# Transformer block: attention, top-2 experts, sigmoid-gated low-rank channel mixing

A Trainium2 kernel in Tile, and a series of changes to it. Each change is traced through the code, then its result is given.

`Plan` collects steps with a time each, and `plan.run()` sorts them and issues each step's instructions in that order, so attention, the two expert stages and `channels` are interleaved. In `channels`, 32 units (four batches times eight channel pairs) pass through `factors`, `gates`, `shuffle`, `sums`, `turned_sums` and `back`. Matmuls accumulate in PSUM, ScalarE and VectorE evacuate them, GpSimd works on SBUF tiles, and the 16 DMAs in `shuffle` move 32-partition blocks from `blocks` into `turned`. Precision is kept by writing a value as an F32R high part plus an F32R remainder. Semaphores and slot waits are generated from tracked accesses, and each pool gives a tag `bufs` slots, a slot being released once every accessor of its tile has finished.

## The inputs

The reference program's inputs, by name, type and shape:

~~~text
L0_attn_a_x: float32 [4, 1024, 128]
L0_attn_a_Wk: float32 [128, 128]
L0_attn_a_Wq: float32 [128, 128]
L0_attn_a_Wv: float32 [128, 128]
L0_attn_a_Wo: float32 [128, 128]
L0_attn_a_bo: float32 [128]
L0_attn_a_kln_w: float32 [8]
L0_attn_a_kln_b: float32 [8]
L0_attn_a_qln_w: float32 [8]
L0_attn_a_qln_b: float32 [8]
L0_attn_b_ternary_factor_u: float32 [1024, 128]
L0_attn_b_ternary_factor_v: float32 [1024, 128]
L0_ffn_ln1_g: float32 [128]
L0_ffn_ln1_b: float32 [128]
L0_ffn_attn_w: float32 [128, 128]
L0_ffn_ln2_g: float32 [128]
L0_ffn_ln2_b: float32 [128]
L0_ffn_gate_w: float32 [8, 128]
L0_ffn_gate_proj: float32 [8, 512, 128]
L0_ffn_up_proj: float32 [8, 512, 128]
L0_ffn_down_proj: float32 [8, 128, 512]
~~~

## The kernel

This version passes the check below. Parts that the changes do not touch are left out, as marked.

~~~python
import math
from contextlib import ExitStack
import concourse.bass as bass
import concourse.tile as tile
from concourse import mybir
from concourse._compat import with_exitstack
from concourse.masks import make_identity
F32 = mybir.dt.float32
F32R = mybir.dt.float32r
BF16 = mybir.dt.bfloat16
I32 = mybir.dt.int32
U32 = mybir.dt.uint32
AF = mybir.ActivationFunctionType
ALU = mybir.AluOpType
AX = mybir.AxisListType
PSUM = bass.MemoryType.PSUM
DRAM = bass.MemoryType.DRAM
P = 128
EPS = 1e-5
MASKED = -1e30
B, T, E = 4, 1024, 128
NT = T // P
H, D = 16, 8
HS = 4
HP = 32
C, R = 16, 64
NPAIR = C // 2
SCALE = 0.03125
NE, INTER = 8, 512
NFC = INTER // P
TOP = 2
GB = 2
GT = GB * NT
SLOTS = GT * TOP + NE - 1
CH = 512
TC = CH // P
HL = 4
LATE = 5
class Plan:
    def __init__(self):
        self.events, self.streams = [], []
    def spread(self, start, end, costs, steps):
        if isinstance(costs, int):
            costs = [1] * costs
        self.streams.append(steps)
        done, pace = 0, (end - start) / sum(costs)
        for c in costs:
            self.events.append((start + (done + c / 2) * pace, len(self.events), steps))
            done += c
    def at(self, time, what):
        def once():
            yield what
        self.spread(time, time, 1, once())
    def run(self):
        for _, _, steps in sorted(self.events, key=lambda e: e[:2]):
            next(steps)()
        for steps in self.streams:
            assert next(steps, None) is None
# ... lines 59 to 86 left out
):
    nc = tc.nc
    plan = Plan()
    const = ctx.enter_context(tc.tile_pool(name="const", bufs=1))
    ps_m = ctx.enter_context(tc.tile_pool(name="ps_m", bufs=1, space=PSUM))
    xs = const.tile([P, B * NT, E], F32, name="xs")
# ... lines 93 to 96 left out
    wqkv = const.tile([P, 3, E], F32, name="wqkv")
    for n, w in enumerate((wq, wk, wv)):
        nc.scalar.dma_start(out=wqkv[:, n, :], in_=w)
    hw_in = const.tile([P, 2, D], F32, name="hw_in")
    hb_in = const.tile([P, 2, D], F32, name="hb_in")
# ... lines 102 to 107 left out
    wo_sb = const.tile([P, E], F32, name="wo_sb")
    nc.sync.dma_start(out=wo_sb, in_=wo)
    bo_sb = const.tile([P, E], F32, name="bo_sb")
    nc.sync.dma_start(out=bo_sb, in_=bo.partition_broadcast(P))
    lnp = const.tile([P, 4], F32, name="lnp")
    for n, v in enumerate((ln1_g, ln1_b, ln2_g, ln2_b)):
        nc.sync.dma_start(out=lnp[:, n : n + 1], in_=v.unsqueeze(1))
    aw_sb = const.tile([P, E], F32, name="aw_sb")
    nc.sync.dma_start(out=aw_sb, in_=attn_wT)
    gw_sb = const.tile([P, NE], F32, name="gw_sb")
    nc.sync.dma_start(out=gw_sb, in_=gate_wT)
    ident = const.tile([P, P], F32, name="ident")
    make_identity(nc, ident)
    ident_r = const.tile([P, P], F32R, name="ident_r")
    nc.vector.tensor_copy(ident_r, ident)
    ident16 = const.tile([P, P], BF16, name="ident16")
    nc.vector.tensor_copy(ident16, ident)
    mask16 = const.tile([P, P], BF16, name="mask16")
# ... lines 126 to 135 left out
    rank = const.tile([P, NE], F32, name="rank")
    ones16 = const.tile([P, P], BF16, name="ones16")
    above = const.tile([P, P], BF16, name="above")
    steps_1 = const.tile([P, P], F32, name="steps_1")
    steps_p = const.tile([P, SLOTS + 1], F32, name="steps_p")
    lane = const.tile([P, 1], F32, name="lane")
    tile_of = const.tile([P, GT * TOP], F32, name="tile_of")
    base_e = const.tile([P, TC], F32, name="base_e")
    neg_half = const.tile([P, 1], F32, name="neg_half")
# ... lines 145 to 171 left out
    def pools_from(*specs):
        stack = ExitStack()
        got = [
            stack.enter_context(
                tc.tile_pool(name=n, bufs=bufs, space=space, side=side, reuse_waits="tile")
                if space is not None
                else tc.tile_pool(name=n, bufs=bufs, side=side, reuse_waits="tile")
            )
            for n, bufs, space, side in specs
        ]
        return got, stack.close
    def split(hi, lo, src):
        nc.vector.tensor_copy(hi, src)
        nc.vector.tensor_tensor(lo, src, hi.bitcast(F32), ALU.subtract)
    def inv_std(dst, var):
        nc.vector.tensor_scalar_add(dst, var, EPS)
        half = neg_half
        for k in range(1, len(dst.shape) - 1):
            half = half.unsqueeze(k)
        nc.gpsimd.tensor_tensor(dst, dst, half.to_broadcast(list(dst.shape)), ALU.pow)
    def layer_norm(dst, src, apply=None):
        n = src.shape[1]
        st = ln.tile([P, NT, 6], F32, name="ln_st")
        mv = ln.tile([P, NT, 2], F32, name="ln_mv")
        rs = ln.tile([P, NT], F32, name="ln_rs")
# ... lines 197 to 210 left out
    def turned(src, half, evacuate, pool=None):
        first = src(half * TC)
        r = first.dtype == F32R
        ps = (pool or ps_m).tile([P, CH], first.dtype, name="ps_tr", tag="misc")
        for k in range(TC):
            t = src(half * TC + k)
            nc.tensor.transpose(ps[:, k * P : (k + 1) * P], t, ident_r if r else ident)
        evacuate(slice(half * CH, (half + 1) * CH), ps.bitcast(F32) if r else ps)
    HALVES = range(NT // TC)
    ln = ctx.enter_context(tc.tile_pool(name="ln", bufs=2))
    def attention():
# ... lines 222 to 232 left out
        hw = one.tile([P, 2, H, D], F32, name="hw")
        hb = one.tile([P, 2, H, D], F32, name="hb")
# ... lines 235 to 237 left out
        for n in range(2):
            w = wqkv[:, n, :].rearrange("p (h d) -> p h d", d=D)
            mean = one.tile([P, H], F32, name="w_mean")
# ... lines 241 to 243 left out
        qps = [r_one.tile([P, NT, HS, HP], F32R, name=f"pad_q{n}") for n in range(2)]
        kps = [r_one.tile([P, NT, HS, HP], F32R, name=f"pad_k{n}") for n in range(2)]
        vps = [one.tile([P, NT, HS, HP], F32, name=f"pad_v{n}") for n in range(2)]
        kzs = [
            [p.tile([P, T], F32R, name=f"kz{n}{g}") for g in range(HS)]
# ... lines 249 to 257 left out
        def project(b):
            qkv = qkvs[b] = r_two.tile([P, NT, 3 * E], F32, name="qkv")
            def norm(half):
                lo = b * NT + half * TC
                layer_norm(xn, xs[:, lo : lo + TC, :], nc.gpsimd if b else None)
            def product(t):
                ps = ps_m.tile([P, CH], F32, name="ps_qkv", tag="misc")
                nc.tensor.matmul(
                    ps[:, : 3 * E],
                    nT[:, t % TC * P : (t % TC + 1) * P],
                    wqkv.rearrange("p n e -> p (n e)"),
                    start=True,
                    stop=True,
                )
                nc.scalar.copy(qkv[:, t, :], ps[:, : 3 * E])
                sq = r_two.tile([P, 2 * H, D], F32, name="h_sq")
                nc.scalar.activation(sq, ps[:, : 2 * E].rearrange("p (g d) -> p g d", d=D), AF.Square)
                nc.vector.tensor_reduce(rs[:, t], sq, AX.X, ALU.add)
            def root():
                nc.vector.tensor_scalar(rs, rs, 1.0 / D, EPS, op0=ALU.mult, op1=ALU.add)
                nc.vector.reciprocal(rs, rs)
                nc.scalar.activation(rs, rs, AF.Sqrt)
            def heads(lo, n):
                g = 2 * H
                flat = qkv[:, lo : lo + n, : 2 * E]
                qk = flat.rearrange("p t (g d) -> p t g d", d=D)
                eng = nc.gpsimd if b else nc.vector
                nc.vector.tensor_tensor(
                    qk, qk, rs[:, lo : lo + n].unsqueeze(3).to_broadcast([P, n, g, D]), ALU.mult
                )
                for w, op in ((hw, ALU.mult), (hb, ALU.add)):
                    w = w.rearrange("p n h d -> p (n h d)").unsqueeze(1)
                    eng.tensor_tensor(flat, flat, w.to_broadcast([P, n, 2 * E]), op)
            rs = r_one.tile([P, NT, 2 * H], F32, name="h_rs")
            for half in HALVES:
                xn = r_two.tile([P, TC, E], F32, name="xn")
                nT = r_two.tile([P, CH], F32, name="nT")
# ... lines 295 to 305 left out
        def own(n, which):
            b, s = units[n]
            c0 = which * E + s * HS * D
            return qkvs[b][:, :, c0 : c0 + HS * D].rearrange("p t (g d) -> p t g d", d=D)
        def fill(n):
            qp, kp = qps[n % 2], kps[n % 2]
            def block(pad, k):
                return pad[:, :, :, k * D : (k + 1) * D]
            split(block(kp, 0), block(kp, 1), own(n, 1))
            nc.gpsimd.tensor_copy(block(kp, 2), block(kp, 0).bitcast(F32))
            split(block(qp, 0), block(qp, 2), own(n, 0))
            nc.gpsimd.tensor_copy(block(qp, 1), block(qp, 0).bitcast(F32))
            nc.gpsimd.memset(qp[:, :, :, 3 * D : 3 * D + 2].bitcast(F32), 0.0)
        def fill_values(n):
            nc.gpsimd.tensor_copy(vps[n % 2][:, :, :, :D], own(n, 2))
        def head_set(n):
            kz, qp, kp = kzs[n % 2], qps[n % 2], kps[n % 2]
            kT = r_one.tile([P, T], F32R, name="kT")
            qT = r_one.tile([P, T], F32R, name="qT")
            qmT = two.tile([P, T], F32R, name="qmT")
            mx = two.tile([P, NT, HS, 2], F32, name="mx")
            neg = two.tile([P, NT, HS], F32, name="neg")
            sets[n] = (kz, qmT)
            def turn(pad, half, evacuate):
                turned(lambda t: pad[:, t].rearrange("p g d -> p (g d)"), half, evacuate)
            def apart(half, g):
                r, c = slice(g * HP, (g + 1) * HP), slice(half * CH, (half + 1) * CH)
                nc.scalar.copy(kz[g][r, c], kT[r, c].bitcast(F32))
            def maxima(i, pair, c0, cw, diagonal):
                for g in (2 * pair, 2 * pair + 1):
                    ps = ps_mx.tile([P, CH], F32, name="ps_max")
# ... lines 337 to 348 left out
            def finish(half):
                tiles = slice(half * TC, (half + 1) * TC)
                m = mx[:, tiles, :, 0]
                if half:
                    nc.vector.tensor_tensor(m, m, mx[:, tiles, :, 1], ALU.max)
                nc.vector.tensor_scalar_mul(neg[:, tiles], m, -1.0)
                split(qp[:, tiles, :, 3 * D], qp[:, tiles, :, 3 * D + 1], neg[:, tiles])
# ... lines 356 to 358 left out
            for half in HALVES:
                for g in range(HS):
                    yield lambda: apart(half, g)
            for half in HALVES:
                for i in range(half * TC, (half + 1) * TC):
                    w = (i + 1) * P
# ... lines 365 to 368 left out
                yield lambda: finish(half)
                yield lambda: turn(qp, half, lambda c, ps: nc.vector.tensor_copy(qmT[:, c], ps))
        late, avs = [], {}
        def weigh(n):
            b, s = units[n]
            if s == 0:
                outs[b] = two.tile([P, NT, E], F32, name="o_tok")
            def scores(c, j, pair):
# ... lines 377 to 379 left out
                ex = exps.tile([P, 2, CH], F32, name="ex")
                for i in range(2):
                    ps = ps_sc.tile([P, CH], F32, name="ps_s")
                    nc.tensor.matmul(
                        ps[:, off:],
                        kz[2 * pair + i][:, j * P : (j + 1) * P],
                        qmT[:, c * CH + off : (c + 1) * CH],
                        start=True,
                        stop=not diagonal,
                    )
                    if diagonal:
                        nc.tensor.matmul(
                            ps[:, off : off + P], mask16, ident16, start=False, stop=True
                        )
                    nc.scalar.activation(ex[:, i, off:], ps[:, off:], AF.Exp)
                late.append((n, c, j, pair, off, ex))
                if pair and len(late) > 3:
                    values()
            for c in HALVES:
                for j in range(TC * (c + 1)):
                    for pair in range(2):
                        yield lambda: scores(c, j, pair)
        def values():
            pairs = [late.pop(0) for _ in range(2)]
            n, c, j, _, off, _ = pairs[0]
            if (n, c) not in avs:
                avs[n, c] = ps_av.tile([P, CH], F32, name="ps_av")
# ... lines 407 to 416 left out
        def divide(n, c):
            b, s = units[n]
            av = two.tile([P, CH], F32, name="av_sb")
            nc.scalar.copy(av, avs.pop((n, c)))
            def scaled(_, ps):
                pv = ps.rearrange("p (t g d) -> p t g d", t=TC, d=HP)
                rc = two.tile([P, TC, HS], F32, name="rc")
                nc.vector.reciprocal(rc, pv[:, :, :, D])
                nc.vector.tensor_tensor(
                    outs[b][:, c * TC : (c + 1) * TC, s * HS * D : (s + 1) * HS * D].rearrange(
                        "p t (g d) -> p t g d", d=D
                    ),
                    pv[:, :, :, :D],
                    rc.unsqueeze(3).to_broadcast([P, TC, HS, D]),
                    ALU.mult,
                )
            turned(lambda t: av[:, t * P : (t + 1) * P], 0, scaled)
        def project_out(b):
            oT = one.tile([P, T], F32, name="oT")
            def product(half):
                ps = ps_m.tile([P, TC, E], F32, name="ps_y", tag="misc")
                for k in range(TC):
                    t = half * TC + k
                    nc.tensor.matmul(
                        ps[:, k, :], oT[:, t * P : (t + 1) * P], wo_sb, start=True, stop=True
                    )
                y = two.tile([P, TC, E], F32, name="y")
                nc.vector.tensor_tensor(
                    y, ps, bo_sb.unsqueeze(1).to_broadcast([P, TC, E]), ALU.add
                )
                t0 = b * NT + half * TC
                xt = xs[:, t0 : t0 + TC, :]
                nc.gpsimd.tensor_tensor(xt, xt, y, ALU.add)
            for half in HALVES:
                yield lambda: turned(
                    lambda t: outs[b][:, t, :], half, lambda c, ps: nc.scalar.copy(oT[:, c], ps)
                )
                yield lambda: product(half)
        set_costs = [300] * 4 + [100] * 8
        for i in range(NT):
            widths = [min(CH, (i + 1) * P - c0) for c0 in range(0, (i + 1) * P, CH)]
            set_costs += [w + 80 for w in widths for _ in range(2)]
            set_costs += [400] * 2 if i % TC == TC - 1 else []
        weigh_costs = [
            CH - max(0, j * P - c * CH) + 60
            for c in HALVES
            for j in range(TC * (c + 1))
            for _ in range(2)
        ]
        for b in range(B):
            plan.spread(4 * b - 3.9, 4 * b - 1.9, 17, project(b))
            plan.spread(4 * b + 4.1, 4 * b + 4.3, 4, project_out(b))
        for n in range(end):
            plan.at(n - 1.3, lambda n=n: fill(n))
            plan.at(n - 0.9, lambda n=n: fill_values(n))
            plan.spread(n - 0.98, n - 0.1, set_costs, head_set(n))
            plan.spread(n, n + 1, weigh_costs, weigh(n))
        plan.at(end - 1 + 0.001, close_prep)
        def rest():
            while late:
                values()
        plan.at(end + 0.05, rest)
        plan.at(end + 0.35, lambda: (close_ps(), close_main()))
    mo = ctx.enter_context(tc.tile_pool(name="mo", bufs=1))
    mo2 = ctx.enter_context(tc.tile_pool(name="mo2", bufs=2))
    mo4 = ctx.enter_context(tc.tile_pool(name="mo4", bufs=4))
    dram = ctx.enter_context(tc.tile_pool(name="dram", bufs=2, space=DRAM))
    def experts(start, ready, opens, side, last):
        groups, held = {}, {}
        def group(g):
            if g not in groups:
                groups[g] = dict(
                    tokens=dram.tile([GT * P, E], F32, name="tokens"),
                    outs=dram.tile([SLOTS * P, E], F32, name="outs"),
                    chosen=mo2.tile([P, GT, TOP, NE], BF16, name="chosen"),
                    shares=mo2.tile([P, GT, TOP], F32, name="shares"),
                    slot=mo2.tile([P, GT * TOP], U32, name="slot"),
                    token=mo2.tile([P, SLOTS], U32, name="token"),
                    expert=mo2.tile([1, SLOTS], I32, name="expert"),
                )
            return groups[g]
        def load():
            (w,), held["close_lo"] = pools_from(("m_lo", 1, None, side))
            w_lo = held["lo"] = w.tile([P, NE, 2, INTER], F32R, name="w_lo")
            def one(e):
                for k, src in enumerate((gate_projT, up_projT)):
                    nc.sync.dma_start(out=w_lo[:, e, k, :].bitcast(F32), in_=src[:, e])
            for e in range(NE):
                yield lambda: one(e)
        def halve():
            (w,), held["close_hi"] = pools_from(("m_hi", 1, None, side))
            w_hi = held["hi"] = w.tile([P, NE, 2, INTER], F32R, name="w_hi")
            w_lo = held["lo"]
            def one(e):
                raw = w_lo[:, e].bitcast(F32)
                nc.scalar.copy(w_hi[:, e], raw)
                nc.vector.tensor_tensor(w_lo[:, e], raw, w_hi[:, e].bitcast(F32), ALU.subtract)
            for e in range(NE):
                yield lambda: one(e)
        def open_feed():
            (wdp, two), close = pools_from(("m_wd", 1, None, side), ("m_2", 2, None, side))
            (ps_gu, ps_1), close_ps = pools_from(
                ("m_gu", 2, PSUM, "left"), ("m_ps", 1, PSUM, "left")
            )
            wd = wdp.tile([P, NE, NFC, E], F32, name="wd")
            nc.sync.dma_start(out=wd, in_=down_projT)
            held.update(wd=wd, two=two, ps_gu=ps_gu, ps_1=ps_1)
            held["close_feed"] = lambda: (
                close_ps(),
# ... lines 526 to 529 left out
        def route(b, half):
# ... lines 531 to 534 left out
            h = mo.tile([P, TC, E], F32, name="h", tag="w0")
            nrm = mo.tile([P, TC, E], F32, name="nrm", tag="w1")
            l1T = mo.tile([P, CH], F32, name="l1T", tag="w2")
            tT = mo.tile([P, CH], F32, name="tT", tag="w3")
            def turn(dst, n):
                turned(
                    lambda t: nrm[:, t, :],
                    0,
                    lambda c, ps: nc.scalar.activation(
                        dst,
                        ps,
                        AF.Identity,
                        scale=lnp[:, n : n + 1],
                        bias=lnp[:, n + 1 : n + 2],
                    ),
                )
            def mix():
                ps = ps_m.tile([P, TC, E], F32, name="ps_mix", tag="misc")
                for k in range(TC):
                    nc.tensor.matmul(
                        ps[:, k, :], l1T[:, k * P : (k + 1) * P], aw_sb, start=True, stop=True
                    )
                nc.vector.tensor_tensor(h, h, ps, ALU.add)
                nc.gpsimd.tensor_tensor(xb, xb, h, ALU.add)
            def second():
                layer_norm(nrm, h)
                nc.scalar.dma_start(
                    out=gr["tokens"].rearrange("(t p) e -> p t e", p=P)[:, tiles, :], in_=nrm
                )
            def choose():
                ps = ps_m.tile([P, TC, NE], F32, name="ps_lg", tag="misc")
                for t in range(TC):
                    nc.tensor.matmul(
                        ps[:, t, :], tT[:, t * P : (t + 1) * P], gw_sb, start=True, stop=True
                    )
                lg = mo.tile([P, TC, NE], F32, name="lg")
# ... lines 571 to 573 left out
                def top(n):
                    m = mo.tile([P, TC], F32, name=f"top_m{n}")
                    r = mo.tile([P, TC], F32, name="top_r")
                    o = mo.tile(full, F32, name="top_o")
                    nc.vector.tensor_reduce(m, lg, AX.X, ALU.max)
                    nc.vector.tensor_tensor(o, lg, m.unsqueeze(2).to_broadcast(full), ALU.is_equal)
                    nc.vector.tensor_tensor(o, o, rb, ALU.mult)
                    nc.vector.tensor_reduce(r, o, AX.X, ALU.max)
                    c = gr["chosen"][:, tiles, n, :]
                    nc.vector.tensor_tensor(c, rb, r.unsqueeze(2).to_broadcast(full), ALU.is_equal)
                    return m, c
                m1, o1 = top(0)
                nc.vector.scalar_tensor_tensor(lg, o1, MASKED, lg, op0=ALU.mult, op1=ALU.add)
                m2, _ = top(1)
                nc.vector.tensor_tensor(m2, m2, m1, ALU.subtract)
                nc.gpsimd.tensor_tensor(m2, base_e, m2, ALU.pow)
                nc.vector.tensor_scalar_add(m1, m2, 1.0)
                w = gr["shares"][:, tiles]
# ... lines 592 to 594 left out
            yield lambda: layer_norm(nrm, h)
            yield lambda: turn(l1T, 0)
            yield mix
            yield second
            yield lambda: turn(tT, 2)
            yield choose
        def place(g):
# ... lines 602 to 605 left out
            pos = mo.tile([P, n], F32, name="pos")
            table = mo.tile([P, 2, SLOTS], F32, name="table")
            def sums():
                at = mo.tile([P, n, NE], F32, name="at", tag="w0")
                ps = ps_m.tile([P, 2, n, NE], F32, name="ps_pl", tag="misc")
                for k, m in enumerate((above, ones16)):
                    nc.tensor.matmul(
                        ps[:, k].rearrange("p n e -> p (n e)"), m, flat, start=True, stop=True
                    )
                tot = mo.tile([P, n, NE], F32, name="pl_tot", tag="w1")
                run = [mo.tile([P, n, NE], F32, name=f"pl_run{k}", tag=f"w{k + 2}") for k in range(2)]
# ... lines 617 to 624 left out
                tiles = mo.tile([P, NE], F32, name="pl_tiles")
                more = mo.tile([P, NE, GT], F32, name="pl_more")
# ... lines 627 to 634 left out
                ends = [mo.tile([P, NE], F32, name=f"pl_end{k}") for k in range(2)]
# ... lines 636 to 641 left out
                base = mo.tile([P, NE], F32, name="pl_base")
                nc.vector.tensor_tensor(base, end, tiles, ALU.subtract)
                nc.vector.tensor_scalar_mul(base, base, float(P))
                nc.vector.tensor_tensor(at, at, have, ALU.add)
                nc.vector.tensor_tensor(at, at, tot, ALU.subtract)
                nc.vector.tensor_tensor(
                    at, at, base.unsqueeze(1).to_broadcast([P, n, NE]), ALU.add
# ... lines 649 to 653 left out
                past = mo.tile(full, F32, name="pl_past", tag="w2")
                which = mo.tile([1, SLOTS], F32, name="pl_which")
# ... lines 656 to 664 left out
            def rows(lo, m):
                cols = slice(lo, lo + m)
                full = [P, m, SLOTS + 1]
                ge = mo.tile(full, F32, name="pl_ge", tag="w0")
                row = mo.tile([P, m], F32, name="pl_row")
                oh_p = mo.tile([P, m, P], BF16, name="oh_p", tag="w1")
                oh_t = mo.tile([P, m, 2, SLOTS], BF16, name="oh_t", tag="w2")
# ... lines 672 to 681 left out
                hot = oh_t[:, :, 1, :]
                nc.vector.tensor_tensor(hot, ge[:, :, :SLOTS], ge[:, :, 1:], ALU.subtract)
                nc.vector.tensor_tensor(
                    oh_t[:, :, 0, :],
# ... lines 686 to 697 left out
                ps = ps_m.tile([P, 2, SLOTS], F32, name="ps_tb", tag="misc")
# ... lines 699 to 706 left out
                if lo:
                    nc.vector.tensor_tensor(table, table, ps, ALU.add)
                else:
                    nc.vector.tensor_copy(table, ps)
                if lo + m == n:
# ... lines 712 to 719 left out
        def feed(g):
            gr = group(g)
            got, xT, hid, hT = {}, {}, {}, {}
            def gather(j):
                got[j] = mo4.tile([P, E], F32, name="got", tag="row")
                nc.gpsimd.indirect_dma_start(
                    out=got[j],
                    out_offset=None,
                    in_=gr["tokens"],
                    in_offset=bass.IndirectOffsetOnAxis(ap=gr["token"][:, j : j + 1], axis=0),
                )
            def enter(j):
                two = held["two"]
                ps = held["ps_1"].tile([P, P], F32, name="ps_xT")
                nc.tensor.transpose(ps, got.pop(j), ident)
                xa = two.tile([P, P], F32, name="xa")
                hi = two.tile([P, P], F32R, name="x_hi")
                lo = two.tile([P, P], F32R, name="x_lo")
                nc.vector.tensor_scalar(
                    xa, ps, lnp[:, 2:3], lnp[:, 3:4], op0=ALU.mult, op1=ALU.add
                )
                split(hi, lo, xa)
                xT[j] = (hi, lo)
            def hidden(j):
                two, w_hi, w_lo = held["two"], held["hi"], held["lo"]
                hi, lo = xT.pop(j)
                e = nc.tensor.value_load(gr["expert"][:, j : j + 1], min_val=0, max_val=NE - 1)
                ps = held["ps_gu"].tile([P, 2, INTER], F32, name="ps_gu")
                for x, w, n in ((hi, w_hi, 0), (hi, w_lo, 1), (lo, w_hi, 2)):
                    for k in range(2):
                        nc.tensor.matmul(
# ... lines 751 to 756 left out
                sg = two.tile([P, INTER], F32, name="sg")
                nc.scalar.activation(sg, ps[:, 0, :], AF.Silu)
                h = two.tile([P, INTER], F32, name="hid")
                nc.vector.tensor_tensor(h, sg, ps[:, 1, :], ALU.mult)
                hid[j] = (e, h)
            def turn(j):
                e, h = hid.pop(j)
                ps = held["ps_1"].tile([P, NFC, P], F32, name="ps_hT")
                for f in range(NFC):
                    nc.tensor.transpose(ps[:, f, :], h[:, f * P : (f + 1) * P], ident)
                t = held["two"].tile([P, NFC, P], F32, name="hT")
                nc.scalar.copy(t, ps)
                hT[j] = (e, t)
            def down(j):
                e, t = hT.pop(j)
                ps = held["ps_1"].tile([P, E], F32, name="ps_dn")
# ... lines 773 to 780 left out
                y = held["two"].tile([P, E], F32, name="y")
                nc.vector.tensor_copy(y, ps)
                nc.sync.dma_start(out=gr["outs"][j * P : (j + 1) * P, :], in_=y)
            stages = ((gather, 0), (enter, 3), (hidden, 4), (turn, 5), (down, 6))
            def step(k):
                for what, delay in stages:
                    if 0 <= k - delay < SLOTS:
                        what(k - delay)
            for k in range(SLOTS + 6):
                yield lambda: step(k)
        def merge(g):
            gr = group(g)
            def add(t):
                for k in range(TOP):
                    c = t * TOP + k
                    y = mo4.tile([P, E], F32, name="back", tag="row")
                    nc.gpsimd.indirect_dma_start(
                        out=y,
                        out_offset=None,
# ... lines 800 to 814 left out
        def routes(b, begin, length):
            for half in HALVES:
                at = begin + half * length / 2
                plan.spread(at, at + length / 2, 7, route(b, half))
        for b in range(B - 1):
            routes(b, ready(b), 2.4)
        plan.spread(ready(1) + 2.5, ready(1) + 3.6, 5, place(0))
        for at, n, steps in opens:
            plan.spread(*at, n, {"load": load, "halve": halve}[steps]())
        plan.at(start + 0.36, open_feed)
        begin = start + 0.1
        plan.spread(begin, begin + 4.4, SLOTS + 6, feed(0))
        routes(B - 1, start + 0.6, 1.4)
        plan.spread(start + 2, start + 3.4, 5, place(1))
        plan.spread(start + 4.1, start + 8.5, SLOTS + 6, feed(1))
        plan.spread(start + 5.2, start + 8.4, GT, merge(0))
        plan.at(start + 8.6, lambda: held["close_feed"]())
        plan.spread(start + 8.7, start + 8.7 + (0.1 if last else 1.3), GT, merge(1))
    def channels(start):
        units = [(b, pr) for b in range(B) for pr in range(NPAIR)]
        end = start + len(units)
        pools, closers, held, made, facs, zTs, gTs = {}, {}, {}, {}, {}, [], {}
        late, acc = [], {}
        def opened(what, *specs):
            got, closers[what] = pools_from(*specs)
            return got
        def open_prep():
            pools["z"], pools["hl"] = opened(
                "prep", ("c_z", 1, None, "left"), ("c_hl", 2, None, "left")
            )
            zTs[:] = [pools["z"].tile([P, T], F32R, name=f"z_{n}") for n in ("hi", "lo")]
        def open_main():
            pools["one"], pools["two"], pools["three"] = opened(
                "main",
                ("c_one", 1, None, "right"),
                ("c_two", 2, None, "right"),
                ("c_three", 3, None, "right"),
            )
            pools["l_two"], pools["l_three"] = opened(
                "mid", ("c_l2", 2, None, "left"), ("c_l3", 3, None, "left")
            )
            pools["f"], pools["v"], pools["q"], pools["p"] = opened(
                "ps",
                ("c_f", 3, PSUM, "left"),
# ... lines 859 to 862 left out
        def normalise(b):
            hi, lo = zTs
            for half in HALVES:
                qz = pools["hl"].tile([P, TC, E], F32, name="qz", bufs=1)
                lo_t = b * NT + half * TC
                yield lambda: layer_norm(qz, xs[:, lo_t : lo_t + TC, :])
                yield lambda: turned(
                    lambda t: qz[:, t % TC, :], half, lambda c, ps: split(hi[:, c], lo[:, c], ps)
                )
        def factor(m, kind):
            cols = slice(units[m][1] * P, (units[m][1] + 1) * P)
            pool = pools["hl"] if kind == 0 else pools["two"]
            raw = pool.tile([P, 2, P], F32, name=f"f_raw{kind}", bufs=1)
            hi = pool.tile([P, 2, P], F32R, name=f"f_hi{kind}", bufs=kind + 1)
            lo = pool.tile([P, 2, P], F32R, name=f"f_lo{kind}", bufs=kind + 1)
            for w, f in enumerate(((fac_uT, fac_vT), (fac_u, fac_v))[kind]):
                nc.sync.dma_start(out=raw[:, w, :], in_=f[cols, :] if kind else f[:, cols])
            nc.vector.tensor_scalar_mul(raw, raw, SCALE)
            split(hi, lo, raw)
            facs[m, kind] = (hi, lo)
        def factors(m):
            two, three = pools["l_two"], pools["l_three"]
            ua = [two.tile([P, T], F32R, name=f"ua{i}") for i in range(2)]
            tk_u = pools["three"].tile([P, NT, 2, R], F32, name="tk_u")
            vs = {}
            made[m] = (ua, tk_u, vs)
            hls = {}
            def open_half(half):
                vs[half] = (
                    [three.tile([P, CH], F32R, name=f"vh{i}") for i in range(2)],
                    [three.tile([P, CH], F32R, name=f"vl{i}") for i in range(2)],
                    three.tile([P, TC, 2, R], F32, name="tk_v"),
                )
            def product(t):
                if t % TC == 0:
                    open_half(t // TC)
                zh, zl = zTs
                ps = pools["p"].tile([P, 4, R], F32, name="ps_pr", tag="misc")
                cols = slice(t * P, (t + 1) * P)
                o = ps.rearrange("p g r -> p (g r)")
                fh, fl = (f.rearrange("p w r -> p (w r)") for f in facs[m, 0])
                nc.tensor.matmul(o, zh[:, cols], fh, start=True, stop=False)
                nc.tensor.matmul(o, zh[:, cols], fl, start=False, stop=False)
                nc.tensor.matmul(o, zl[:, cols], fh, start=False, stop=True)
                hl = hls[t] = pools["hl"].tile([P, 4, 2, R], F32R, name="hl", bufs=HL)
                nc.scalar.copy(tk_u[:, t], ps[:, :2])
                nc.scalar.copy(vs[t // TC][2][:, t % TC], ps[:, 2:])
                split(hl[:, :, 0, :], hl[:, :, 1, :], ps)
            def turn(half, g):
                i = g % 2
                def evacuate(cols, ps):
                    if g < 2:
                        nc.scalar.copy(ua[i][:, cols], ps)
                    else:
                        vh, vl, _ = vs[half]
                        for r in (slice(0, R), slice(R, P)):
                            nc.vector.tensor_copy(vh[i][r], ps[:R])
                            nc.scalar.copy(vl[i][r], ps[R:])
                turned(
                    lambda t: hls[t][:, g].rearrange("p h r -> p (h r)"),
                    half,
                    evacuate,
                    ps_m if g % 2 else pools["p"],
                )
            for half in HALVES:
                for t in range(half * TC, (half + 1) * TC):
                    yield lambda: product(t)
                for g in range(4):
                    yield lambda: turn(half, g)
        def gates(m):
            b, pr = units[m]
            ua, _, vs = made[m]
            def step(j, c):
                vh, vl, _ = vs[j // TC]
                q, i = divmod(j, 2)
                cols = slice(c * CH, (c + 1) * CH)
                rows = slice(j % TC * P, (j % TC + 1) * P)
                qh = pools["l_three"].tile([P, 2, CH], F32, name="qh")
                for ch in range(2):
                    ps = pools["f"].tile([P, CH], F32, name="ps_f")
                    nc.tensor.matmul(ps, vh[ch][:, rows], ua[ch][:, cols], start=True, stop=False)
                    nc.tensor.matmul(ps, vl[ch][:, rows], ua[ch][:, cols], start=False, stop=True)
                    nc.scalar.activation(qh[:, ch, :], ps, AF.Sigmoid)
                if (i, c) == (0, 0):
                    held[m, q] = pools["two"].tile([P, 4, 2, 2 * TC, 2, HP], F32, name="blocks")
                to = held[m, q][:, :, c, :, i, :].rearrange("p a n l -> p n a l")
                nc.vector.transpose(to, qh.rearrange("p h (k a l) -> p (h k) a l", a=4, l=HP))
                late.append((m, j, c, qh))
                if len(late) > 1:
                    sums()
                if (i, c) == (1, 1):
                    shuffle(m, q)
            for j in range(NT):
                for c in HALVES:
                    yield lambda: step(j, c)
        def shuffle(m, q):
            src = held.pop((m, q)).rearrange("p a c n i l -> p a (c n i l)")
            dst = pools["two"].tile([P, 4, 2, 2 * TC, 2, HP], F32, name="turned")
            d = dst.rearrange("p a c n i l -> p a (c n i l)")
            for r in range(4):
                for a in range(4):
                    to = (a + r) % 4
                    nc.sync.dma_start(
                        out=d[to * HP : (to + 1) * HP, a, :],
                        in_=src[a * HP : (a + 1) * HP, to, :],
                    )
            held[m, q] = dst
        def sums():
            m, j, c, qh = late.pop(0)
            if c not in acc:
                acc[c] = pools["v"].tile([P, CH], F32, name="ps_v")
            for ch in reversed(range(2)):
                nc.tensor.matmul(
                    acc[c][ch * R : (ch + 1) * R, :],
                    made[m][2][j // TC][2][:, j % TC, ch, :],
                    qh[:, ch, :],
                    start=j == 0,
# ... lines 980 to 983 left out
        def turned_sums(m, q):
            tk_u = made[m][1]
            def step(j):
                g = held[m, q]
                if j == 0:
                    if q % 2 == 0:
                        held[m, "v"] = pools["q"].tile([P, 2, CH // 2], F32, name="ps_q")
                ps = held[m, "v"][:, q % 2]
                c, k = divmod(j, TC)
                for ch in reversed(range(2)):
                    nc.tensor.matmul(
                        ps[ch * R : (ch + 1) * R, :],
                        tk_u[:, j, ch, :],
                        g[:, :, c, ch * TC + k].rearrange("p a i l -> p i a l"),
                        start=j == 0,
# ... lines 999 to 1005 left out
                yield lambda: step(j)
        def back(m, w, c, ps_v):
            b, pr = units[m]
            v = pools["one"].tile([P, CH], F32, name="vT")
            hi = pools["one"].tile([P, CH], F32R, name="vT_hi")
            lo = pools["one"].tile([P, CH], F32R, name="vT_lo")
            nc.scalar.copy(v, ps_v)
            split(hi, lo, v)
            ps = ps_m.tile([P, CH], F32, name="ps_g", tag="misc")
            fh, fl = (f[:, w, :] for f in facs[m, 1])
            nc.tensor.matmul(ps, fh, hi, start=True, stop=False)
            nc.tensor.matmul(ps, fl, hi, start=False, stop=False)
            nc.tensor.matmul(ps, fh, lo, start=False, stop=True)
            if pr == 0 and w == 0:
                if c == 0:
                    gTs[b] = pools["one"].tile([P, T], F32, name="gT")
                nc.vector.tensor_copy(gTs[b][:, c * CH : (c + 1) * CH], ps)
            else:
                g = gTs[b][:, c * CH : (c + 1) * CH]
                nc.vector.tensor_tensor(g, g, ps, ALU.add)
        def finish(b):
            for half in HALVES:
                t0 = b * NT + half * TC
                xt = xs[:, t0 : t0 + TC, :]
                yield lambda: turned(
                    lambda t: gTs[b][:, t * P : (t + 1) * P],
                    half,
                    lambda c, ps: nc.vector.tensor_tensor(
                        xt, xt, ps.rearrange("p (t e) -> p t e", e=E), ALU.add
                    ),
                )
        plan.at(start - 2.5, open_prep)
        plan.at(start - 1.3, open_main)
        for b in range(B):
            t = start + b * NPAIR
            if b:
                plan.spread(t - 0.98, t - 0.92, 4, normalise(b))
            else:
                plan.spread(t - 2.2, t - 1.8, 4, normalise(b))
            plan.spread(t + NPAIR + 0.75, t + NPAIR + 0.8, 2, finish(b))
        for m in range(len(units)):
            t = start + m
            plan.at(t - 1.25 if m else t - 1.29, lambda m=m: factor(m, 0))
            plan.at(t + 0.1, lambda m=m: factor(m, 1))
            plan.spread(t - 0.9, t - 0.02, 16, factors(m))
            plan.spread(t, t + 1, 16, gates(m))
            for q in range(4):
                at = t + (4 * (q + 1) + LATE) / 16
                plan.spread(at, at + 0.25, 8, turned_sums(m, q))
        def rest():
            while late:
                sums()
# ... lines 1058 to 1070 left out
    experts(
# ... lines 1072 to 1074 left out
        "left",
        True,
    )
    plan.run()
# ... lines 1079 to 1107 left out
def kernel(**inputs):
    import numpy as _np
    import concourse.bacc as _bacc
    from concourse.bass_utils import run_bass_kernel_spmd as _run
    nc = _bacc.Bacc("TRN2", target_bir_lowering=False, num_devices=1)
    arrays, args = {}, []
    for name, a in _layouts({k: _np.asarray(v) for k, v in inputs.items()}).items():
        a = _np.ascontiguousarray(a)
        arrays[f"in_{name}_dram"] = a
        args.append(
            nc.dram_tensor(
                f"in_{name}_dram", a.shape, mybir.dt.from_np(a.dtype), kind="ExternalInput"
            ).ap()
        )
    args.append(nc.dram_tensor("out_0_dram", (B, T, E), F32, kind="ExternalOutput").ap())
    with tile.TileContext(nc, schedule_with_timeline_sim=True) as tc:
        kernel_body(tc, *args)
    r = _run(nc, [arrays], core_ids=[0])
    return r.results[0]["out_0_dram"]
~~~

## The check

Each version is built for the chip and then run in the instruction-level simulator with its race detector on. The run must end, and the outputs must be finite and agree with the reference within bounds. A version can fail by a data race (a PSUM bank conflict among them), a semaphore race, a deadlock, NaN or inf, wrong values, a read of memory that it has not written, or a refusal by the build. The simulator fills memory that was never written with NaN and refuses most reads of bytes that still belong to an earlier tile. Tile gives a tile its slot at its first write; tiles of one tag take their slots in the order in which the code first writes them, while other ready work may be reordered; a deadlock over slots is found when the kernel is built.

## Change 1, to the kernel above

~~~diff
--- before.py
+++ after.py
@@ -1009,8 +1009,9 @@
             v = pools["one"].tile([P, CH], F32, name="vT")
             hi = pools["one"].tile([P, CH], F32R, name="vT_hi")
             lo = pools["one"].tile([P, CH], F32R, name="vT_lo")
+            nc.scalar.copy(hi, ps_v)
             nc.scalar.copy(v, ps_v)
-            split(hi, lo, v)
+            nc.gpsimd.tensor_tensor(lo, v, hi.bitcast(F32), ALU.subtract)
             ps = ps_m.tile([P, CH], F32, name="ps_g", tag="misc")
             fh, fl = (f[:, w, :] for f in facs[m, 1])
             nc.tensor.matmul(ps, fh, hi, start=True, stop=False)
~~~

In `back`, `hi` is now written by a scalar copy of `ps_v` rather than by `split`, and `lo` is computed by a GpSimd subtract of `hi` from `v`. Two things are to be checked: whether `lo` receives the remainder of `v` against the rounded `hi` from operands GpSimd can reach, and whether `ps_v` keeps its PSUM slot until both scalar copies have read it.

`back` now issues `nc.scalar.copy(hi, ps_v)`, `nc.scalar.copy(v, ps_v)` and then `nc.gpsimd.tensor_tensor(lo, v, hi.bitcast(F32), ALU.subtract)`. The tiles `v`, `hi` and `lo` come from `pools["one"]`, opened as `("c_one", 1, None, "right")`, which is SBUF. The Trainium skill, page "PSUM — Partial Sum Buffer", states that GpSimd cannot access PSUM, and `ps_v` is not an operand of the subtract. `v` holds the fp32 sum and `hi` the F32R form of the same sum. The bitcast reads the bits that ScalarE stored, so `lo` is the remainder against that rounding. Tracked dependencies put the subtract after both copies and the matmul on `lo` after the subtract.

Both copies are accessors of `ps_v`, and a slot is released only after all accessors. A later tile's first matmul in that slot therefore waits for two reads instead of one. The copies also wait for the single slots of `vT_hi` and `vT`, which the preceding call's matmuls and subtract release. Those instructions stand earlier in the code, so no wait closes on itself.

Verdict: it passes the check.

Result: the version passed the check.

## Change 2, to the kernel above

~~~diff
--- before.py
+++ after.py
@@ -897,7 +897,8 @@
                 if t % TC == 0:
                     open_half(t // TC)
                 zh, zl = zTs
-                ps = pools["p"].tile([P, 4, R], F32, name="ps_pr", tag="misc")
+                pool = ps_m if t % 2 else pools["p"]
+                ps = pool.tile([P, 4, R], F32, name="ps_pr", tag="misc")
                 cols = slice(t * P, (t + 1) * P)
                 o = ps.rearrange("p g r -> p (g r)")
                 fh, fl = (f.rearrange("p w r -> p (w r)") for f in facs[m, 0])
@@ -905,9 +906,13 @@
                 nc.tensor.matmul(o, zh[:, cols], fl, start=False, stop=False)
                 nc.tensor.matmul(o, zl[:, cols], fh, start=False, stop=True)
                 hl = hls[t] = pools["hl"].tile([P, 4, 2, R], F32R, name="hl", bufs=HL)
-                nc.scalar.copy(tk_u[:, t], ps[:, :2])
-                nc.scalar.copy(vs[t // TC][2][:, t % TC], ps[:, 2:])
-                split(hl[:, :, 0, :], hl[:, :, 1, :], ps)
+                nc.scalar.copy(hl[:, :, 0, :], ps)
+                for w, tk in enumerate((tk_u[:, t], vs[t // TC][2][:, t % TC])):
+                    nc.scalar.copy(tk, ps[:, 2 * w : 2 * w + 2])
+                    mine = hl[:, 2 * w : 2 * w + 2]
+                    nc.gpsimd.tensor_tensor(
+                        mine[:, :, 1, :], tk, mine[:, :, 0, :].bitcast(F32), ALU.subtract
+                    )
             def turn(half, g):
                 i = g % 2
                 def evacuate(cols, ps):
@@ -1120,7 +1125,7 @@
             ).ap()
         )
     args.append(nc.dram_tensor("out_0_dram", (B, T, E), F32, kind="ExternalOutput").ap())
-    with tile.TileContext(nc, schedule_with_timeline_sim=True) as tc:
+    with tile.TileContext(nc, linearize=True) as tc:
         kernel_body(tc, *args)
     r = _run(nc, [arrays], core_ids=[0])
     return r.results[0]["out_0_dram"]
~~~

It alternates `ps_pr` between `ps_m` and `pools["p"]`, builds `hl` by scalar copies and GpSimd subtracts, and replaces `schedule_with_timeline_sim=True` with `linearize=True`. Two things are to be checked: whether each `turned` tile that `shuffle` writes finds a slot whose `turned_sums` reads come earlier in the linear order, and whether both halves of `hl` are complete before `turn` transposes them.

`gates(m)` places 16 steps over `t` to `t + 1`, step s at s + 0.5 sixteenths, and calls `shuffle(m, q)` at s = 4q + 3. The `turned` tiles are thus first written at 3.5, 7.5, 11.5 and 15.5 sixteenths. With `LATE = 5`, `turned_sums(m, 0)` spreads its eight steps from 9 to 13, at 9.25, 9.75 and so on up to 12.75. Each step reads another part of `g = held[m, q]`.

`c_two` has two slots for `turned`. In unit 0, q = 0 and q = 1 take them. The first DMA of q = 2, at 11.5, needs a third. Steps 0 to 4 of q = 0 are issued by then, while steps 5, 6 and 7 stand at 11.75, 12.25 and 12.75, and q = 1 is read only from 13.25. Under `linearize=True` these reads stay behind the DMA, and the DMA waits for them. The circle is closed.

For `hl`, one copy fills all four high parts, and the loop over `w` fills low parts 0–1 and 2–3. Four `product` steps precede the four `turn` steps of a half. That place holds, but the build cannot get past `turned`.

Verdict: it deadlocks.

Result: the version deadlocked.

~~~text
DeadlockException: Deadlock detected!
Tile turned_14681 (needed by I-14682, InstDMACopy from kernel.py::970) is waiting for a slot of tag 'turned' (without tag= or offset=, a tile's tag is its name) of pool 'c_two' (bufs=2); all of that tag's slots are held by turned_14453, turned_14560.
If the tiles on a line above must be live at the same time, raise bufs= for their tag or give some of them another tag.
  line 1128, in kernel: with tile.TileContext(nc, linearize=True) as tc:
~~~

## Change 3, on top of change 1

~~~diff
--- before.py
+++ after.py
@@ -833,6 +833,7 @@
     def channels(start):
         units = [(b, pr) for b in range(B) for pr in range(NPAIR)]
         end = start + len(units)
+        FACTORS = ((-0.98, -0.6), (-0.48, -0.15))
         pools, closers, held, made, facs, zTs, gTs = {}, {}, {}, {}, {}, [], {}
         late, acc = [], {}
         def opened(what, *specs):
@@ -880,12 +881,15 @@
             nc.vector.tensor_scalar_mul(raw, raw, SCALE)
             split(hi, lo, raw)
             facs[m, kind] = (hi, lo)
-        def factors(m):
+        def factors(m, part):
             two, three = pools["l_two"], pools["l_three"]
-            ua = [two.tile([P, T], F32R, name=f"ua{i}") for i in range(2)]
-            tk_u = pools["three"].tile([P, NT, 2, R], F32, name="tk_u")
-            vs = {}
-            made[m] = (ua, tk_u, vs)
+            if part == 0:
+                made[m] = (
+                    [two.tile([P, T], F32R, name=f"ua{i}") for i in range(2)],
+                    pools["three"].tile([P, NT, 2, R], F32, name="tk_u"),
+                    {},
+                )
+            ua, tk_u, vs = made[m]
             hls = {}
             def open_half(half):
                 vs[half] = (
@@ -897,7 +901,8 @@
                 if t % TC == 0:
                     open_half(t // TC)
                 zh, zl = zTs
-                ps = pools["p"].tile([P, 4, R], F32, name="ps_pr", tag="misc")
+                pool = ps_m if t % 2 else pools["p"]
+                ps = pool.tile([P, 4, R], F32, name="ps_pr", tag="misc")
                 cols = slice(t * P, (t + 1) * P)
                 o = ps.rearrange("p g r -> p (g r)")
                 fh, fl = (f.rearrange("p w r -> p (w r)") for f in facs[m, 0])
@@ -905,9 +910,13 @@
                 nc.tensor.matmul(o, zh[:, cols], fl, start=False, stop=False)
                 nc.tensor.matmul(o, zl[:, cols], fh, start=False, stop=True)
                 hl = hls[t] = pools["hl"].tile([P, 4, 2, R], F32R, name="hl", bufs=HL)
-                nc.scalar.copy(tk_u[:, t], ps[:, :2])
-                nc.scalar.copy(vs[t // TC][2][:, t % TC], ps[:, 2:])
-                split(hl[:, :, 0, :], hl[:, :, 1, :], ps)
+                nc.scalar.copy(hl[:, :, 0, :], ps)
+                for w, tk in enumerate((tk_u[:, t], vs[t // TC][2][:, t % TC])):
+                    nc.scalar.copy(tk, ps[:, 2 * w : 2 * w + 2])
+                    mine = hl[:, 2 * w : 2 * w + 2]
+                    nc.gpsimd.tensor_tensor(
+                        mine[:, :, 1, :], tk, mine[:, :, 0, :].bitcast(F32), ALU.subtract
+                    )
             def turn(half, g):
                 i = g % 2
                 def evacuate(cols, ps):
@@ -924,11 +933,10 @@
                     evacuate,
                     ps_m if g % 2 else pools["p"],
                 )
-            for half in HALVES:
-                for t in range(half * TC, (half + 1) * TC):
-                    yield lambda: product(t)
-                for g in range(4):
-                    yield lambda: turn(half, g)
+            for t in range(part * TC, (part + 1) * TC):
+                yield lambda: product(t)
+            for g in range(4):
+                yield lambda: turn(part, g)
         def gates(m):
             b, pr = units[m]
             ua, _, vs = made[m]
@@ -1048,7 +1056,8 @@
             t = start + m
             plan.at(t - 1.25 if m else t - 1.29, lambda m=m: factor(m, 0))
             plan.at(t + 0.1, lambda m=m: factor(m, 1))
-            plan.spread(t - 0.9, t - 0.02, 16, factors(m))
+            for half, (lo, hi) in enumerate(FACTORS):
+                plan.spread(t + lo, t + hi, 8, factors(m, half))
             plan.spread(t, t + 1, 16, gates(m))
             for q in range(4):
                 at = t + (4 * (q + 1) + LATE) / 16
~~~

It splits `factors` into two parts timed by `FACTORS`, alternates `ps_pr` between `ps_m` and `pools["p"]`, and builds `hl` with scalar copies and GpSimd subtracts. Two things are to be checked: whether `normalise` is issued for the columns of `zTs` that each `product` reads before that `product`, and whether each new `tk_v` finds a slot that `sums` can release without a cycle of waits.

For b ≥ 1, `normalise(b)` has four events at t − 0.9725, −0.9575, −0.9425 and −0.9275, the second and fourth being the `turned` calls that write columns 0–511 and 512–1023 of `zTs`. `factors(m, 0)` steps every 0.0475, so `product(0)` stands at t − 0.95625, after the second event. Products 0 to 3 read only columns 0–511. `product(4)` opens part 1 at t − 0.459375, after the fourth event. For b = 0, `normalise` ends before t − 1.8. Every column read is written earlier in the code.

`tk_v` has three slots in `c_l3`, so tile (m, 0) needs the release of (m − 2, 1), and tile (m, 1) that of (m − 1, 0). Through `late`, `sums` runs one step behind `gates`. The last read of (m − 2, 1) is made in step 0 of `gates(m - 1)`, at t − 0.96875, before −0.95625. The last read of (m − 1, 0) is made in step 8, at t − 0.46875, before −0.459375. Both reads precede the writes that wait for them, and neither needs the new tile, so the waits only point backwards.

Verdict: it passes the check.

Result: the version passed the check.

## Change 4, on top of change 3

~~~diff
--- before.py
+++ after.py
@@ -1017,9 +1017,8 @@
             v = pools["one"].tile([P, CH], F32, name="vT")
             hi = pools["one"].tile([P, CH], F32R, name="vT_hi")
             lo = pools["one"].tile([P, CH], F32R, name="vT_lo")
-            nc.scalar.copy(hi, ps_v)
             nc.scalar.copy(v, ps_v)
-            nc.gpsimd.tensor_tensor(lo, v, hi.bitcast(F32), ALU.subtract)
+            split(hi, lo, v)
             ps = ps_m.tile([P, CH], F32, name="ps_g", tag="misc")
             fh, fl = (f[:, w, :] for f in facs[m, 1])
             nc.tensor.matmul(ps, fh, hi, start=True, stop=False)
~~~

In `back`, `hi` and `lo` are again produced from `v` by `split` on the vector engine, and only `v` is copied from `ps_v`. Two things are to be checked: whether `lo` holds `v` minus the rounded `hi` before the matmuls into `ps_g` read it, and whether waits for the `misc` slot shared by `ps_pr`, `ps_tr` and `ps_g` form no cycle with the vector work.

`split(hi, lo, v)` issues `nc.vector.tensor_copy(hi, src)` and then a vector subtract of `hi.bitcast(F32)` from `v`. `v` is written by `nc.scalar.copy(v, ps_v)`. The Trainium skill, page "VectorE: DVE Perf Modes", says that program order alone does not make a same-engine read-after-write safe. The generated semaphores cover the tracked read of `hi`, so the subtract sees the rounded values. The third matmul into `ps_g` reads `lo` and waits for that subtract in the same way.

`ps_m` is opened with `bufs=1`, so `misc` has one slot there for `ps_tr`, `ps_g` and the odd-`t` `ps_pr`. `ps_g` takes it at its first matmul, when the vector copy into `hi` is already done. What may still be pending is the subtract, which reads SBUF and writes `vT_lo`. The preceding call's third matmul freed that slot before its own `ps_g` was released. `ps_pr` is evacuated by three ScalarE copies and by no vector instruction. First writes follow code order, and neither instruction of `split` asks for a `misc` slot, so the vector work adds no wait that leads back to it.

Verdict: it passes the check.

Result: the version passed the check.

## Change 5, to the kernel above

~~~diff
--- before.py
+++ after.py
@@ -833,6 +833,7 @@
     def channels(start):
         units = [(b, pr) for b in range(B) for pr in range(NPAIR)]
         end = start + len(units)
+        FACTORS = ((-0.98, -0.6), (-0.48, -0.15))
         pools, closers, held, made, facs, zTs, gTs = {}, {}, {}, {}, {}, [], {}
         late, acc = [], {}
         def opened(what, *specs):
@@ -1120,7 +1121,7 @@
             ).ap()
         )
     args.append(nc.dram_tensor("out_0_dram", (B, T, E), F32, kind="ExternalOutput").ap())
-    with tile.TileContext(nc, schedule_with_timeline_sim=True) as tc:
+    with tile.TileContext(nc, linearize=True) as tc:
         kernel_body(tc, *args)
     r = _run(nc, [arrays], core_ids=[0])
     return r.results[0]["out_0_dram"]
~~~

It adds the constant `FACTORS` to `channels`, where nothing reads it, and builds the kernel with `linearize=True` in place of `schedule_with_timeline_sim=True`. Two things are to be checked: whether each `tk_v` first written in `product` finds a slot whose reads by `sums` are issued earlier, and whether each `turned` tile first written in `shuffle` finds a slot whose reads by `turned_sums` are issued earlier.

Nothing reads `FACTORS`, so `factors(m)` keeps its 16 steps from t − 0.9 to t − 0.02, 0.055 apart. `tk_v` has three slots in `c_l3`. `product(0)` stands at t − 0.8725 and needs the slot of (m − 2, 1), last read by `sums` in step 0 of `gates(m - 1)`, at t − 0.96875. `product(4)` stands at t − 0.4325 and needs that of (m − 1, 0), last read in step 8, at t − 0.46875. Both reads are issued earlier, so this place holds in linear order.

`turned` has two slots in `c_two`. `shuffle(m, q)` runs in step 4q + 3 of `gates`, which is 3.5, 7.5 and 11.5 sixteenths for q = 0, 1, 2. `turned_sums(m, 0)` reads its tile in eight steps from 9.25 to 12.75, and q = 1 is read from 13.25 on.

In unit 0, at 11.5, q = 0 and q = 1 hold both slots, and three reads of q = 0, at 11.75, 12.25 and 12.75, are still to come. The first DMA of q = 2 waits for those reads, and `linearize=True` keeps them behind that DMA. Neither can proceed.

Verdict: it deadlocks.

Result: the version deadlocked.

~~~text
DeadlockException: Deadlock detected!
Tile turned_14666 (needed by I-14667, InstDMACopy from kernel.py::966) is waiting for a slot of tag 'turned' (without tag= or offset=, a tile's tag is its name) of pool 'c_two' (bufs=2); all of that tag's slots are held by turned_14443, turned_14548.
If the tiles on a line above must be live at the same time, raise bufs= for their tag or give some of them another tag.
  line 1124, in kernel: with tile.TileContext(nc, linearize=True) as tc:
~~~
